# Node-update write-back shared among Vector, Scalar and GpSimd, with semaphores merged in the update and attention stages and one reordering in the slice-token loop

A Trainium2 kernel in raw Bass, reviewed for correctness before it was run.

## The reference

~~~python
import numpy as np
import jax
import jax.numpy as jnp
def _softmax(x, axis=-1):
    return jax.nn.softmax(x, axis=axis)
def _gelu(x):
    return jax.nn.gelu(x, approximate=True)
def _silu(x):
    return jax.nn.silu(x)
def _sigmoid(x):
    return jax.nn.sigmoid(x)
def _layernorm(x, axis=-1, eps=1e-05):
    m = jnp.mean(x, axis=axis, keepdims=True)
    v = jnp.var(x, axis=axis, keepdims=True)
    return (x - m) / jnp.sqrt(v + eps)
def _scatter_add(tgt, idx, src, axis=0):
    return tgt.at[idx].add(src)
def _segment_sum(src, seg, n):
    return jax.ops.segment_sum(src, seg, n)
kernel_name = 'mk_gps_d1_gnn_r8_cb3bcf'
def setup_inputs(seed: int=0):
    np.random.seed(seed)
    _w = jnp.asarray
    def _rec_inputs():
        import jax
        import jax.numpy as jnp
        _gk = jax.random.key(seed)
        x = -0.0006008 + 1.001 * jax.random.normal(jax.random.fold_in(_gk, 1), (6250, 256), jnp.float32)
        src = jax.random.randint(jax.random.fold_in(_gk, 2), (100000,), 0, 6250, jnp.int32)
        dst = jnp.minimum((6250 * jax.random.uniform(jax.random.fold_in(_gk, 3), (100000,)) ** 2.0).astype(jnp.int32), 49999)
        _o = jnp.argsort(dst, stable=True)
        src = src[_o]
        dst = dst[_o]
        edge_attr_20 = jax.random.uniform(jax.random.fold_in(_gk, 11), (100000, 20), jnp.float32, 0.0, 1)
        return (x, src, dst, edge_attr_20)
    x, src, dst, edge_attr_20 = _rec_inputs()
    def _L0_gnn_setup():
        import jax, jax.numpy as jnp
        import numpy as np
        N, E, HDIM, NG = (1250, 40000, 256, 20)
        BN_EPS = 1e-05
        key = jax.random.key(seed)
        ks = jax.random.split(key, 12)
        inp = {'x': jax.random.normal(ks[0], (N, HDIM), dtype=jnp.float32), 'rbf': jax.random.uniform(ks[1], (E, NG), dtype=jnp.float32), 'ei': jax.random.randint(ks[2], (2, E), 0, N, dtype=jnp.int64), 'Wf1': jax.random.normal(ks[3], (NG, HDIM), dtype=jnp.float32) / np.sqrt(NG), 'bf1': jnp.zeros((HDIM,), dtype=jnp.float32), 'Wf2': jax.random.normal(ks[4], (HDIM, HDIM), dtype=jnp.float32) / np.sqrt(HDIM), 'bf2': jnp.zeros((HDIM,), dtype=jnp.float32), 'Wu1': jax.random.normal(ks[5], (HDIM, HDIM), dtype=jnp.float32) / np.sqrt(HDIM), 'bu1': jnp.zeros((HDIM,), dtype=jnp.float32), 'Wu2': jax.random.normal(ks[6], (HDIM, HDIM), dtype=jnp.float32) / np.sqrt(HDIM), 'bu2': jnp.zeros((HDIM,), dtype=jnp.float32), 'gamma': jnp.ones((HDIM,), dtype=jnp.float32), 'beta': jnp.zeros((HDIM,), dtype=jnp.float32)}
        return inp
    _L0_gnn_all = _L0_gnn_setup()
    _L0_gnn_in = {k: v for k, v in _L0_gnn_all.items() if k in ('Wf1', 'bf1', 'Wf2', 'bf2', 'Wu1', 'bu1', 'Wu2', 'bu2', 'gamma', 'beta')}
    del _L0_gnn_all
    def _L0_mix_setup():
        import jax, jax.numpy as jnp
        import numpy as np
        B, N, C, H = (8, 2048, 256, 8)
        D = C // H
        GH = C // 4
        key = jax.random.key(seed)
        ks = jax.random.split(key, 6)
        s = 0.02
        return {'x': jax.random.normal(ks[0], (B, N, C), dtype=jnp.float32), 'Wqkv': jax.random.normal(ks[1], (C, 3 * C), dtype=jnp.float32) * s, 'Wproj': jax.random.normal(ks[2], (C, C), dtype=jnp.float32) * s, 'bproj': jnp.zeros((C,), dtype=jnp.float32), 'ln_g': jnp.ones((C,), dtype=jnp.float32), 'ln_b': jnp.zeros((C,), dtype=jnp.float32), 'Wg1': jax.random.normal(ks[3], (C, GH), dtype=jnp.float32) * s, 'bg1': jnp.zeros((GH,), dtype=jnp.float32), 'Wg2': jax.random.normal(ks[4], (GH, C), dtype=jnp.float32) * s, 'bg2': jnp.zeros((C,), dtype=jnp.float32)}
    _L0_mix_all = _L0_mix_setup()
    _L0_mix_in = {k: v for k, v in _L0_mix_all.items() if k in ('Wqkv', 'Wproj', 'bproj', 'ln_g', 'ln_b', 'Wg1', 'bg1', 'Wg2', 'bg2')}
    del _L0_mix_all
    def _L0_ffn_setup():
        import jax, jax.numpy as jnp
        import numpy as np
        DIM = 256
        H = 8
        D = 64
        G = 64
        INNER = H * D
        SCALE = D ** (-0.5)
        key = jax.random.key(seed)
        ks = jax.random.split(key, 12)
        B, N = (4, 2048)
        x = jax.random.normal(ks[0], (B, N, DIM), dtype=jnp.float32)
        s = lambda fan_in: 1.0 / np.sqrt(fan_in)
        W_fx = jax.random.normal(ks[1], (DIM, INNER), dtype=jnp.float32) * s(DIM)
        b_fx = jnp.zeros((INNER,), dtype=jnp.float32)
        W_x = jax.random.normal(ks[2], (DIM, INNER), dtype=jnp.float32) * s(DIM)
        b_x = jnp.zeros((INNER,), dtype=jnp.float32)
        A = jax.random.normal(ks[3], (G, D), dtype=jnp.float32)
        Q, _ = jnp.linalg.qr(A.T)
        W_slice = Q[:, :G].astype(jnp.float32)
        b_slice = jnp.zeros((G,), dtype=jnp.float32)
        W_q = jax.random.normal(ks[4], (D, D), dtype=jnp.float32) * s(D)
        W_k = jax.random.normal(ks[5], (D, D), dtype=jnp.float32) * s(D)
        W_v = jax.random.normal(ks[6], (D, D), dtype=jnp.float32) * s(D)
        W_out = jax.random.normal(ks[7], (INNER, DIM), dtype=jnp.float32) * s(INNER)
        b_out = jnp.zeros((DIM,), dtype=jnp.float32)
        temperature = jnp.ones((1, H, 1, 1), dtype=jnp.float32) * 0.5
        return {'x': x, 'W_fx': W_fx, 'b_fx': b_fx, 'W_x': W_x, 'b_x': b_x, 'W_slice': W_slice, 'b_slice': b_slice, 'W_q': W_q, 'W_k': W_k, 'W_v': W_v, 'W_out': W_out, 'b_out': b_out, 'temperature': temperature}
    _L0_ffn_all = _L0_ffn_setup()
    _L0_ffn_in = {k: v for k, v in _L0_ffn_all.items() if k in ('W_fx', 'b_fx', 'W_x', 'b_x', 'W_slice', 'b_slice', 'W_q', 'W_k', 'W_v', 'W_out', 'b_out', 'temperature')}
    del _L0_ffn_all
    return {'x': x, 'src': src, 'dst': dst, 'edge_attr_20': edge_attr_20, 'L0_gnn_Wf1': _L0_gnn_in['Wf1'], 'L0_gnn_bf1': _L0_gnn_in['bf1'], 'L0_gnn_Wf2': _L0_gnn_in['Wf2'], 'L0_gnn_bf2': _L0_gnn_in['bf2'], 'L0_gnn_Wu1': _L0_gnn_in['Wu1'], 'L0_gnn_bu1': _L0_gnn_in['bu1'], 'L0_gnn_Wu2': _L0_gnn_in['Wu2'], 'L0_gnn_bu2': _L0_gnn_in['bu2'], 'L0_gnn_gamma': _L0_gnn_in['gamma'], 'L0_gnn_beta': _L0_gnn_in['beta'], 'L0_mix_Wqkv': _L0_mix_in['Wqkv'], 'L0_mix_Wproj': _L0_mix_in['Wproj'], 'L0_mix_bproj': _L0_mix_in['bproj'], 'L0_mix_ln_g': _L0_mix_in['ln_g'], 'L0_mix_ln_b': _L0_mix_in['ln_b'], 'L0_mix_Wg1': _L0_mix_in['Wg1'], 'L0_mix_bg1': _L0_mix_in['bg1'], 'L0_mix_Wg2': _L0_mix_in['Wg2'], 'L0_mix_bg2': _L0_mix_in['bg2'], 'L0_ffn_W_fx': _L0_ffn_in['W_fx'], 'L0_ffn_b_fx': _L0_ffn_in['b_fx'], 'L0_ffn_W_x': _L0_ffn_in['W_x'], 'L0_ffn_b_x': _L0_ffn_in['b_x'], 'L0_ffn_W_slice': _L0_ffn_in['W_slice'], 'L0_ffn_b_slice': _L0_ffn_in['b_slice'], 'L0_ffn_W_q': _L0_ffn_in['W_q'], 'L0_ffn_W_k': _L0_ffn_in['W_k'], 'L0_ffn_W_v': _L0_ffn_in['W_v'], 'L0_ffn_W_out': _L0_ffn_in['W_out'], 'L0_ffn_b_out': _L0_ffn_in['b_out'], 'L0_ffn_temperature': _L0_ffn_in['temperature']}
def reference(x, src, dst, edge_attr_20, L0_gnn_Wf1, L0_gnn_bf1, L0_gnn_Wf2, L0_gnn_bf2, L0_gnn_Wu1, L0_gnn_bu1, L0_gnn_Wu2, L0_gnn_bu2, L0_gnn_gamma, L0_gnn_beta, L0_mix_Wqkv, L0_mix_Wproj, L0_mix_bproj, L0_mix_ln_g, L0_mix_ln_b, L0_mix_Wg1, L0_mix_bg1, L0_mix_Wg2, L0_mix_bg2, L0_ffn_W_fx, L0_ffn_b_fx, L0_ffn_W_x, L0_ffn_b_x, L0_ffn_W_slice, L0_ffn_b_slice, L0_ffn_W_q, L0_ffn_W_k, L0_ffn_W_v, L0_ffn_W_out, L0_ffn_b_out, L0_ffn_temperature):
    import jax
    import jax.numpy as jnp
    def _L0_gnn_ref(x, rbf, Wf1, bf1, Wf2, bf2, Wu1, bu1, Wu2, bu2, gamma, beta, ei):
        import jax, jax.numpy as jnp
        import numpy as np
        N, E, HDIM, NG = (1250, 40000, 256, 20)
        BN_EPS = 1e-05
        row, col = (ei[0], ei[1])
        filt = jax.nn.silu(rbf @ Wf1 + bf1) @ Wf2 + bf2
        msg = x[col] * filt
        agg = jax.ops.segment_sum(msg, row, num_segments=x.shape[0])
        h = jax.nn.silu(agg @ Wu1 + bu1) @ Wu2 + bu2
        mean = jnp.mean(h, axis=0)
        var = jnp.mean(jnp.square(h - mean), axis=0)
        bn = gamma * (h - mean) * jax.lax.rsqrt(var + BN_EPS) + beta
        return x + bn
    def _L0_mix_ref(x, Wqkv, Wproj, bproj, ln_g, ln_b, Wg1, bg1, Wg2, bg2):
        import jax, jax.numpy as jnp
        import numpy as np
        B, N, C, H = (8, 2048, 256, 8)
        D = C // H
        GH = C // 4
        b, n, c = x.shape
        h, d = (H, D)
        qkv = (x @ Wqkv).reshape(b, n, 3, h, d)
        q, k, v = (qkv[:, :, 0], qkv[:, :, 1], qkv[:, :, 2])
        k = jax.nn.softmax(k, axis=1)
        context = jnp.einsum('bnhd,bnhv->bhdv', k, v)
        out = jnp.einsum('bnhd,bhdv->bnhv', q, context).reshape(b, n, c)
        mu = jnp.mean(x, axis=-1, keepdims=True)
        var = jnp.var(x, axis=-1, keepdims=True)
        xn = (x - mu) * jax.lax.rsqrt(var + 1e-05) * ln_g + ln_b
        hgate = jax.nn.gelu(xn @ Wg1 + bg1, approximate=False)
        gate = jax.nn.sigmoid(hgate @ Wg2 + bg2)
        return out * gate @ Wproj + bproj
    def _L0_ffn_ref(x, W_fx, b_fx, W_x, b_x, W_slice, b_slice, W_q, W_k, W_v, W_out, b_out, temperature):
        import jax, jax.numpy as jnp
        import numpy as np
        DIM = 256
        H = 8
        D = 64
        G = 64
        INNER = H * D
        SCALE = D ** (-0.5)
        B, N, _ = x.shape
        fx_mid = (x @ W_fx + b_fx).reshape(B, N, H, D).transpose(0, 2, 1, 3)
        x_mid = (x @ W_x + b_x).reshape(B, N, H, D).transpose(0, 2, 1, 3)
        temp = jnp.clip(temperature, 0.1, 5.0)
        slice_weights = jax.nn.softmax((x_mid @ W_slice + b_slice) / temp, axis=-1)
        slice_norm = slice_weights.sum(axis=2)
        slice_token = jnp.einsum('bhnc,bhng->bhgc', fx_mid, slice_weights)
        slice_token = slice_token / (slice_norm[..., None] + 1e-05)
        q = slice_token @ W_q
        k = slice_token @ W_k
        v = slice_token @ W_v
        attn = jax.nn.softmax(jnp.einsum('bhgc,bhkc->bhgk', q, k) * SCALE, axis=-1)
        out_slice = jnp.einsum('bhgk,bhkc->bhgc', attn, v)
        out_x = jnp.einsum('bhgc,bhng->bhnc', out_slice, slice_weights)
        out_x = out_x.transpose(0, 2, 1, 3).reshape(B, N, INNER)
        return out_x @ W_out + b_out
    edge_index = jnp.stack([src, dst])
    xn = _layernorm(x, axis=-1)
    x = x + _L0_gnn_ref(xn, edge_attr_20, L0_gnn_Wf1, L0_gnn_bf1, L0_gnn_Wf2, L0_gnn_bf2, L0_gnn_Wu1, L0_gnn_bu1, L0_gnn_Wu2, L0_gnn_bu2, L0_gnn_gamma, L0_gnn_beta, edge_index) + _L0_mix_ref(xn[None], L0_mix_Wqkv, L0_mix_Wproj, L0_mix_bproj, L0_mix_ln_g, L0_mix_ln_b, L0_mix_Wg1, L0_mix_bg1, L0_mix_Wg2, L0_mix_bg2)[0]
    x = x + _L0_ffn_ref(_layernorm(x, axis=-1)[None], L0_ffn_W_fx, L0_ffn_b_fx, L0_ffn_W_x, L0_ffn_b_x, L0_ffn_W_slice, L0_ffn_b_slice, L0_ffn_W_q, L0_ffn_W_k, L0_ffn_W_v, L0_ffn_W_out, L0_ffn_b_out, L0_ffn_temperature)[0]
    return x
_drawn_inputs = setup_inputs
def setup_inputs(seed=0):
    import zlib
    import numpy as np
    out = dict(_drawn_inputs(seed))
    spreads = {'L0_gnn_bf1': (0.0, 0.568),
     'L0_gnn_bf2': (0.0, 0.292),
     'L0_gnn_bu1': (0.0, 2.0),
     'L0_gnn_bu2': (0.0, 2.0),
     'L0_gnn_gamma': (1.0, 0.6),
     'L0_gnn_beta': (0.0, 0.8),
     'L0_mix_bproj': (0.0, 0.8),
     'L0_mix_ln_g': (1.0, 0.6),
     'L0_mix_ln_b': (0.0, 0.8),
     'L0_mix_bg1': (0.0, 0.8),
     'L0_mix_bg2': (0.0, 0.8),
     'L0_ffn_b_fx': (0.0, 0.562),
     'L0_ffn_b_x': (0.0, 2.0),
     'L0_ffn_b_slice': (0.0, 2.0),
     'L0_ffn_b_out': (0.0, 0.8),
     'L0_ffn_temperature': (0.5, 0.6)}
    factors = {'L0_mix_Wqkv': 8.0,
     'L0_mix_Wproj': 8.0,
     'L0_mix_Wg1': 8.0,
     'L0_mix_Wg2': 8.0,
     'L0_ffn_W_x': 23.668,
     'L0_ffn_W_slice': 24.134,
     'L0_ffn_W_q': 22.761,
     'L0_ffn_W_k': 22.462,
     'L0_ffn_W_fx': 2.892}
    for name, (base, spread) in spreads.items():
        noise = np.random.default_rng([zlib.crc32(name.encode()), seed]).standard_normal(out[name].shape)
        drawn = base * np.exp(spread * noise) if base else spread * noise
        out[name] = jnp.asarray(drawn.astype(out[name].dtype))
    for name, factor in factors.items():
        out[name] = (out[name] * factor).astype(out[name].dtype)
    return out
~~~

## The kernel before

This version passed the check below.

Parts that the change does not touch are left out, as marked.

~~~python
from contextlib import ExitStack
import concourse.bass as bass
from concourse import mybir
from concourse.alu_op_type import AluOpType as ALU
F32 = mybir.dt.float32
F32R = mybir.dt.float32r
I32 = mybir.dt.int32
I16 = mybir.dt.int16
U8 = mybir.dt.uint8
ACT = mybir.ActivationFunctionType
X = mybir.AxisListType.X
ds = bass.ds
P = 128
NODES, C = 6250, 256
CB = C // P
NT = -(-NODES // P)
TAIL = NODES - (NT - 1) * P
NPAD = NT * P
GT = 7
NG = NT // GT
GC = GT * P
HC = GC // 2
EDGES, EF = 100000, 20
ET = 8
EC = ET * P
NCH = 2 * -(-EDGES // (2 * EC))
EPAD = NCH * EC
TRASH = NODES
PAD_SRC = NODES + P
ROWS = -(-(PAD_SRC + 1) // P) * P
CLEARS = 8
HALF_RANGE = 63
TABLES = 4
FIRST_EXP = 127 + HALF_RANGE
SUM_STEPS = 3
X_PARTS = (0, 1, 3, 5)
ATTR_HIGH = ((0, 20), (40, 104))
ATTR_LOW = (64, 84)
LOW_ROWS = slice(64, 64 + 2 * EF)
ID_BYTES = 3 * EC
FAR = 255.0
PAIRS = ET // 2
PC = 2 * P
NW = NCH * PAIRS
HALF = P // 2
MH, MD = 8, 32
GH = C // 4
FH, FD, FG = 8, 64, 64
HG = FH * FG
HGB = HG // P
EPS = 1e-5
BIAS_ROWS = P
LOW_ROW = 32
XW = C + 2
# ... lines 55 to 82 left out
MOMENT_STEPS = 7
# ... lines 84 to 103 left out
def opening(nc, sem, sb, g):
# ... lines 105 to 148 left out
    FILL_ZEROS, FILL_SQUARES, FILL_IDENT, FILL_COLS, FILL_SRC = 1, 3, 4, 7, 8
    OFFSET_STEPS = 2
    ALL_WEIGHTS = 16 * (len(g.weights) - 1) + 32 * len(g.biases)
# ... lines 152 to 170 left out
    WIN_ENDS, WIN_BASES = 4, 5
# ... lines 172 to 175 left out
    with nc.Block() as block:
# ... lines 177 to 240 left out
        def _(pool):
            G = nc.gpsimd
# ... lines 243 to 260 left out
        def _(pe):
            T = nc.tensor
# ... lines 263 to 325 left out
        def _(act):
            A = nc.scalar
# ... lines 328 to 408 left out
        def _(dve):
            V = nc.vector
# ... lines 411 to 636 left out
PLACES = 4 * 14
AT_STORE, AT_LOAD = 0, 4
AT_HIDDEN = (6, 8)
AT_SUM = (12, 13, 14, 15)
AT_GATE = (24, 28, 32, 36)
AT_QUERY = (26, 30, 34, 38)
AT_PROJ = (42, 45, 48, 51)
K_PER, T_PER = 10, 4
AT_WEIGHTS = 2
def edge_loads(g):
# ... lines 647 to 651 left out
    HE = EC // 2
# ... lines 653 to 667 left out
def messages_and_attention(nc, sem, sb, g):
    HE = EC // 2
# ... lines 670 to 686 left out
    FOLD_DONE = 2 + CB
# ... lines 688 to 734 left out
    with nc.Block() as block:
# ... lines 736 to 790 left out
        def _(pool):
            def gather(c, j):
                pool.wait_ge(gath_copied, PAIRS * c + j + 1)
                for t in range(2):
                    n = ET * c + 2 * j + t
                    nc.gpsimd.indirect_dma_start(
                        gathered[:, j, t, :], None, g.xhl_dram,
                        bass.IndirectOffsetOnAxis(ap=g.dst_all[:, n:n + 1], axis=0)).then_inc(wide_in, 16)
                pool.wait_ge(wide_in, 32 * (PAIRS * c + j + 1))
                for t in range(2):
                    n = ET * c + 2 * j + t
# ... lines 802 to 805 left out
            def scatter(c, j):
                pool.wait_ge(out_ready, PAIRS * c + j + 1)
                pool.wait_ge(sum_ready, PAIRS * c + j + 1)
                for t in range(2 * j, 2 * j + 2):
                    k = table_of(c, t)
                    before = added_by(k, c, t) - 1
                    if is_first(c) and t < TABLES:
                        pool.wait_ge(g.table_clear[k], 16 * CLEARS)
                    else:
                        pool.wait_ge(added[k], 16 * before)
                    nc.gpsimd.indirect_dma_start(
                        g.sums_dram[k], bass.IndirectOffsetOnAxis(ap=out_idx[:, ET * c + t:ET * c + t + 1], axis=0),
# ... lines 818 to 834 left out
            for k in range(TABLES):
                pool.wait_ge(added[k], 16 * added_by(k, NCH - 1, ET - TABLES + k))
        @block.tensor
        def _(pe):
            T = nc.tensor
# ... lines 840 to 957 left out
        def _(act):
            A = nc.scalar
# ... lines 960 to 964 left out
            def copy_sums(c, p, j):
                act.wait_ge(sum_made, PAIRS * c + j + 1)
                if not (isinstance(c, int) and c < 2):
                    for t in range(2 * j, 2 * j + 2):
                        k = table_of(c - 2, t)
                        act.wait_ge(added[k], 16 * added_by(k, c - 2, t))
                A.activation(summed[p][:, ds(2 * j, 2), :], sps[:, :, 0:XW], ACT.Copy).then_inc(sum_ready, 1)
            def high_attr(i, p):
                c = 2 * i + p
                act.wait_ge(attr_in[p], 16 * i + 16)
                if not is_first(i):
                    act.wait_ge(hid_made, 4 * (c - 1))
                A.activation(attr_parts[:, p, :], attr[:, p, :], ACT.Copy).then_inc(attr_rounded, 1)
            def high_half(c, j):
                act.wait_ge(msg_ready, PAIRS * c + j + 1)
                A.activation(msg_high[:, j % 2, :, 0:C], msg[:, j % 2, :, :], ACT.Copy).then_inc(high_ready, 1)
            def copy_rows(c, j):
                act.wait_ge(gath_made, PAIRS * c + j + 1)
                if not is_first(c):
                    act.wait_ge(msg_ready, PAIRS * (c - 1) + j + 1)
                A.activation(gathered[:, j, :, :], gps[:].rearrange("p (t c) -> p t c", c=C),
                             ACT.Copy).then_inc(gath_copied, 1)
            def chunk(i, p, last, work):
                c = 2 * i + p
# ... lines 989 to 1027 left out
        def _(dve):
            V = nc.vector
            def low_attr(c, p):
                dve.wait_ge(attr_rounded, c + 1)
                V.tensor_tensor(attr_parts[LOW_ROWS, p, :], attr[LOW_ROWS, p, :],
                                attr_parts[LOW_ROWS, p, :].bitcast(F32), ALU.subtract).then_inc(attr_ready, 1)
            def indicate(i, p, j):
                c = 2 * i + p
# ... lines 1036 to 1041 left out
            def low_half(c, j):
                dve.wait_ge(high_ready, PAIRS * c + j + 1)
                V.tensor_tensor(msg_low[:, j % 2, :, 0:C], msg[:, j % 2, :, :], msg_high[:, j % 2, :, 0:C].bitcast(F32),
                                ALU.subtract).then_inc(low_ready, 1)
            def equal(i, p, j):
                c = 2 * i + p
# ... lines 1048 to 1054 left out
            def out_rows(c, p, j):
                dve.wait_ge(sum_ready, PAIRS * c + j + 1)
                here = ds(c * ET + 2 * j, 2)
                V.scalar_tensor_tensor(out=redirect[:, j % 2, :], in0=summed[p][:, ds(2 * j, 2), C], scalar=g.first_limit[:, 0:1],
                                       in1=g.to_trash[:, here], op0=ALU.is_gt, op1=ALU.mult).then_inc(redirected, 1)
                dve.wait_ge(redirected, PAIRS * c + j + 1)
                V.tensor_tensor(out_idx[:, here], redirect[:, j % 2, :], g.src_f[:, here], ALU.add).then_inc(out_ready, 1)
            def message(c, j):
                dve.wait_ge(gath_copied, PAIRS * c + j + 1)
# ... lines 1064 to 1087 left out
            def output(s, place):
# ... lines 1089 to 1112 left out
                if place - 1 in AT_PROJ:
# ... lines 1114 to 1118 left out
                    V.tensor_tensor(res[:, here, :], bankK[:, 0:len(tiles) * C].rearrange("p (t c) -> p t c", c=C),
                                    res[:, here, :], ALU.add).then_inc(res_ready, 1)
                    dve.wait_ge(res_ready, 4 * s + k + 1)
                    dve.sem_inc(k_free, 1)
# ... lines 1123 to 1145 left out
UT = 4
UNIT_SIZES = [2] + [UT] * 11 + [3]
UNITS = len(UNIT_SIZES)
UNIT_AT = [sum(UNIT_SIZES[:u]) for u in range(UNITS)]
UC = UT * P
SETS = 4
def unit_tiles(u):
    return range(UNIT_AT[u], UNIT_AT[u] + UNIT_SIZES[u])
def unit_pairs(u):
    tiles = unit_tiles(u)
    return [tiles[i:i + 2] for i in range(0, len(tiles), 2)]
def unit_nodes(u):
    return min(UNIT_SIZES[u] * P, NODES - UNIT_AT[u] * P)
def update_nodes(nc, sem, sb, g):
# ... lines 1160 to 1169 left out
    root = sem("u_root")
    slice_in = g.slice_in
    m = g.mom
    weights = g.update_weights
    weights_in = g.update_in
    res_in = sem("u_res_in")
    parts_in = g.rows_in
    two_ready, late_ready, agg_ready = sem("u_two_ready"), sem("u_late_ready"), sem("u_agg_ready")
    turned, turn_high, turn_low = sem("u_turned"), sem("u_turn_high"), sem("u_turn_low")
    wu_high, wu_low = sem("u_wu_high"), sem("u_wu_low")
    hid_made, hid_ready = sem("u_hid_made"), sem("u_hid_ready")
    hid_rounded, hid_lowered = sem("u_hid_rounded"), sem("u_hid_lowered")
    h_made, h_ready = sem("u_h_made"), sem("u_h_ready")
    stats = sem("u_stats")
    chain = sem("u_chain")
    norm_ready = sem("u_norm_ready")
    back_made, back_ready = sem("u_back_made"), sem("u_back_ready")
    part = [sb(f"part{p}", [P, TABLES, UT, C], F32) for p in range(2)]
    part += [g.res[:, k * TABLES * UT:(k + 1) * TABLES * UT, :].rearrange("p (k t) c -> p k t c", k=TABLES)
# ... lines 1189 to 1198 left out
    sd = sb("bn_sd", [P, CB], F32)
    scale = sb("bn_scale", [P, CB], F32)
    shift = sb("bn_shift", [P, CB], F32)
    w_logit = hT[:, 0, NPAD - CB * HG:NPAD].rearrange("p (b n) -> p b n", b=CB)
    FOLD_HEADS, FOLD_ROW, FOLD_SPREAD = 1, 3, 6
    turn = [g.ps[0], g.ps[1]]
    ups = [g.ps[2], g.ps[3]]
    hps = [g.ps[4], g.ps[5]]
    bps = g.ps[4:8]
    PAIRS_BEFORE = [sum(len(unit_pairs(v)) for v in range(u)) for u in range(UNITS + 1)]
    FOLD_BIAS = 6
    heads = lambda ap: ap.rearrange("p (h n) -> p h n", h=FH)
    wide = lambda ap, n: ap.unsqueeze(2).to_broadcast([n, FH, FG])
    def size(u):
        return len(unit_tiles(u)) * P
    def cols_of(u):
        return ds(UNIT_AT[u] * P, size(u))
    def pair_cols(k, tiles):
        return ds(2 * k * P, len(tiles) * P)
    def by_block(bank, tiles):
        return bank[:, 0:len(tiles) * C].rearrange("p (t f n) -> p f t n", f=CB, n=P)
    def by_tile(ap):
        return ap.rearrange("p f (t n) -> p f t n", n=P)
    with nc.Block() as block:
        @block.sync
        def _(sp):
            def load(u, k):
                n = len(unit_tiles(u))
                sp.dma_start(part[u % SETS][:, k, 0:n, :], split_rows(g.sums_dram[k], UNIT_AT[u], n))\
                  .then_inc(parts_in[u % SETS], 16)
            for u in range(UNITS):
                if u >= SETS:
                    sp.wait_ge(agg_ready, u - SETS + 1)
                for k in range(1, TABLES):
                    load(u, k)
                if u >= SETS:
                    sp.wait_ge(turned, PAIRS_BEFORE[u - SETS + 1])
                load(u, 0)
            parts_end = (SETS - 2) * TABLES * UT
            sp.dma_start(g.res[:, parts_end:NT, :], split_rows(g.res_dram, parts_end, NT - parts_end)).then_inc(res_in, 16)
            for k in range(2, SETS):
                last = (UNITS - 1 - k) // SETS * SETS + k
                sp.wait_ge(agg_ready, last + 1)
                sp.wait_ge(turned, PAIRS_BEFORE[last + 1])
                t0 = (k - 2) * TABLES * UT
                sp.dma_start(g.res[:, t0:t0 + TABLES * UT, :], split_rows(g.res_dram, t0, TABLES * UT)).then_inc(res_in, 16)
        @block.tensor
        def _(pe):
            def turn_sums(u):
                pe.wait_ge(agg_ready, u + 1)
                for k, tiles in enumerate(unit_pairs(u)):
                    if u:
                        pe.wait_ge(turn_low, min(PAIRS_BEFORE[u - 1] + k + 1, PAIRS_BEFORE[u]))
                    for i, t in enumerate(tiles):
                        for b in range(CB):
# ... lines 1254 to 1256 left out
            def hidden(u):
                pe.wait_ge(turn_low, PAIRS_BEFORE[u + 1])
                n = size(u)
                for f in range(CB):
# ... lines 1261 to 1280 left out
            def fold_heads():
                pe.wait_ge(slice_in, 16 * len(g.slice_weights))
                for b in range(CB):
                    for h in range(FH):
# ... lines 1285 to 1290 left out
                    mm = nc.tensor.matmul(g.ps[6][0:1, ds(h * FG, FG)], b_x[:, h:h + 1], w_slice[:], start=True, stop=True)
                mm.then_inc(folded, 1)
            def spread_row():
                for b in range(CB):
                    nc.tensor.matmul(g.ps[7][:], minus_mean[:], w_logit[:, b, :], start=b == 0, stop=False)
                pe.wait_ge(fold, FOLD_BIAS)
                nc.tensor.matmul(g.ps[7][:], mean_row[:], bias[:], start=False, stop=True).then_inc(folded, 1)
            fold_heads()
            turn_sums(0)
            pe.wait_ge(wu_low, 2)
            for u in range(UNITS):
                hidden(u)
                if u + 1 < UNITS:
                    turn_sums(u + 1)
                if u:
                    nodes(u - 1)
                if u == FOLD_ROW:
                    fold_row()
                if u == FOLD_SPREAD:
                    spread_row()
            nodes(UNITS - 1)
            pe.wait_ge(h_ready, CB * UNITS)
            pe.wait_ge(logit_w, 2 * CB)
            for u in range(UNITS):
                pe.wait_ge(norm_ready, CB * (u + 1))
                for k, tiles in enumerate(unit_pairs(u)):
                    n = PAIRS_BEFORE[u] + k
                    if n >= 4:
                        pe.wait_ge(back_ready, n - 3)
                    for i, t in enumerate(tiles):
                        for f in range(CB):
                            mm = nc.tensor.transpose(bps[n % 4][:, ds((i * CB + f) * P, P)],
                                                     hT[:, f, ds(t * P, P)], g.ident[:])
                    mm.then_inc(back_made, 1)
        @block.scalar
        def _(act):
            A = nc.scalar
            def high_sums(u):
                if u:
                    act.wait_ge(hid_made, CB * u)
                for k, tiles in enumerate(unit_pairs(u)):
                    act.wait_ge(turned, PAIRS_BEFORE[u] + k + 1)
                    A.activation(by_tile(agg_high[:, :, pair_cols(k, tiles)]), by_block(turn[k], tiles),
                                 ACT.Copy).then_inc(turn_high, 1)
            def silu(u, f):
                act.wait_ge(hid_made, CB * u + f + 1)
# ... lines 1337 to 1340 left out
            def round_hidden(u, f):
# ... lines 1342 to 1344 left out
                A.activation(hid_high[u % 2][:, f, 0:size(u)], hidT[u % 2][:, f, 0:size(u)],
                             ACT.Copy).then_inc(hid_rounded, 1)
            def copy_h(u, f):
                act.wait_ge(h_made, CB * u + f + 1)
                A.activation(hT[:, f, cols_of(u)], hps[f][:, 0:size(u)], ACT.Identity,
                             bias=g.bu2[:, f:f + 1]).then_inc(h_ready, 1)
            act.wait_ge(weights_in, 16 * len(weights))
            high_sums(0)
            for u in range(UNITS):
# ... lines 1354 to 1358 left out
                    high_sums(u + 1)
                if u:
                    copy_h(u - 1, 0)
                    copy_h(u - 1, 1)
            for f in range(CB):
                copy_h(UNITS - 1, f)
            act.wait_ge(chain, 3)
            A.activation(sd[:], sd[:], ACT.Sqrt).then_inc(chain, 1)
            act.wait_ge(chain, 8)
            for u in range(UNITS):
                for f in range(CB):
                    cols = hT[:, f, cols_of(u)]
                    A.activation(cols, cols, ACT.Identity, bias=shift[:, f:f + 1],
                                 scale=scale[:, f:f + 1]).then_inc(norm_ready, 1)
            act.wait_ge(step, MOMENT_STEPS)
            A.activation(m.rstd[:], m.rstd[:], ACT.Sqrt).then_inc(root, 1)
        @block.gpsimd
        def _(pool):
            G = nc.gpsimd
            def late_sums(u):
                pool.wait_ge(parts_in[u % SETS], g.rows_loaded[u % SETS] + 64 * (u // SETS + 1))
                c, d = (part[u % SETS][:, k, 0:len(unit_tiles(u)), :] for k in (2, 3))
                G.tensor_tensor(c, c, d, ALU.add).then_inc(late_ready, 1)
            def low_hidden(u, f):
                pool.wait_ge(hid_rounded, CB * u + f + 1)
                here = slice(0, size(u))
                G.tensor_tensor(hid_low[u % 2][:, f, here], hidT[u % 2][:, f, here],
                                hid_high[u % 2][:, f, here].bitcast(F32), ALU.subtract).then_inc(hid_lowered, 1)
            for u in range(3):
                late_sums(u)
            for u in range(UNITS):
                for f in range(CB):
                    low_hidden(u, f)
                if u + 3 < UNITS:
                    late_sums(u + 3)
        @block.vector
        def _(dve):
            V = nc.vector
            def gather_sums(u):
                dve.wait_ge(parts_in[u % SETS], g.rows_loaded[u % SETS] + 64 * (u // SETS + 1))
                a, b, c = (part[u % SETS][:, k, 0:len(unit_tiles(u)), :] for k in range(3))
                V.tensor_tensor(a, a, b, ALU.add).then_inc(two_ready, 1)
                dve.wait_ge(two_ready, u + 1)
                dve.wait_ge(late_ready, u + 1)
                V.tensor_tensor(a, a, c, ALU.add).then_inc(agg_ready, 1)
            def low_sums(u):
                for k, tiles in enumerate(unit_pairs(u)):
                    dve.wait_ge(turn_high, PAIRS_BEFORE[u] + k + 1)
                    cols = pair_cols(k, tiles)
                    V.tensor_tensor(by_tile(agg_low[:, :, cols]), by_block(turn[k], tiles),
                                    by_tile(agg_high[:, :, cols].bitcast(F32)), ALU.subtract).then_inc(turn_low, 1)
            def node_stats(u, f):
                dve.wait_ge(h_ready, CB * u + f + 1)
                V.bn_stats(raw[:, f, u, :], hT[:, f, ds(UNIT_AT[u] * P, unit_nodes(u))]).then_inc(stats, 1)
            def fold_heads():
                dve.wait_ge(fold, 4)
# ... lines 1415 to 1429 left out
                    V.tensor_tensor(w_logit[:, b, :], w_logit[:, b, :], g.ps[7][:], ALU.add).then_inc(logit_w, 1)
                dve.wait_ge(logit_w, 2 * CB)
                V.tensor_copy(g.logit_high[:], w_logit).then_inc(logit_w, 1)
                dve.wait_ge(logit_w, 2 * CB + 1)
                V.tensor_tensor(g.logit_low[:], w_logit, g.logit_high[:].bitcast(F32), ALU.subtract)
            V.memset(mean_row[:], 1.0 / C).then_inc(fold, 1)
            V.memset(minus_mean[:], -1.0 / C).then_inc(fold, 1)
            dve.wait_ge(weights_in, 16 * len(weights))
            for k, (w_f, high, low) in enumerate(((g.wu1, wu1h, wu1l), (g.wu2, wu2h, wu2l))):
                V.tensor_copy(high[:], w_f[:]).then_inc(wu_high, 1)
                dve.wait_ge(wu_high, k + 1)
                V.tensor_tensor(low[:], w_f[:], high[:].bitcast(F32), ALU.subtract).then_inc(wu_low, 1)
            dve.wait_ge(slice_in, 16 * len(g.slice_weights))
            V.tensor_scalar(temp[:], temp[:], 0.1, 5.0, ALU.max, ALU.min).then_inc(fold, 1)
            dve.wait_ge(fold, 3)
            V.reciprocal(inv_temp[:], temp[:]).then_inc(fold, 1)
            gather_sums(0)
            low_sums(0)
            gather_sums(1)
            for u in range(UNITS):
                if u + 2 < UNITS:
# ... lines 1451 to 1462 left out
            for f in range(CB):
                node_stats(UNITS - 1, f)
            dve.wait_ge(stats, CB * UNITS)
            for f in range(CB):
                V.bn_aggr(mv[:, f, :], raw[:, f, :, :]).then_inc(chain, 1)
            dve.wait_ge(chain, 2)
            V.tensor_scalar(sd[:], mv[:, :, 1], EPS, None, ALU.add).then_inc(chain, 1)
            dve.wait_ge(chain, 4)
            V.reciprocal(sd[:], sd[:]).then_inc(chain, 1)
            dve.wait_ge(chain, 5)
            V.tensor_tensor(scale[:], g.gamma[:], sd[:], ALU.mult).then_inc(chain, 1)
            dve.wait_ge(chain, 6)
            V.tensor_tensor(shift[:], mv[:, :, 0], scale[:], ALU.mult).then_inc(chain, 1)
            dve.wait_ge(chain, 7)
            V.tensor_tensor(shift[:], g.beta[:], shift[:], ALU.subtract).then_inc(chain, 1)
            dve.wait_ge(res_in, 48)
            for u in range(UNITS):
                for k, tiles in enumerate(unit_pairs(u)):
                    n = PAIRS_BEFORE[u] + k
                    dve.wait_ge(back_made, n + 1)
                    here = g.res[:, tiles[0]:tiles[-1] + 1, :]
                    V.tensor_tensor(here, bps[n % 4][:, 0:len(tiles) * C].rearrange("p (t c) -> p t c", c=C),
                                    here, ALU.add).then_inc(back_ready, 1)
                    dve.wait_ge(back_ready, n + 1)
                    for t in tiles:
                        V.bn_stats(m.raw[:, t, :], g.res[:, t, :]).then_inc(row_stats, 1)
            dve.wait_ge(row_stats, NT)
            combine_moments(nc, dve, m, 0, NT, step, 0)
            dve.wait_ge(root, 1)
            V.reciprocal(m.rstd[:], m.rstd[:]).then_inc(step, 1)
            dve.wait_ge(step, MOMENT_STEPS + 1)
            V.scalar_tensor_tensor(out=m.mean[:], in0=m.mean[:], scalar=-1.0, in1=m.rstd[:], op0=ALU.mult,
                                   op1=ALU.mult).then_inc(step, 1)
            dve.wait_ge(step, MOMENT_STEPS + 2)
            V.tensor_scalar(m.mean[:], m.mean[:], 1.0, None, ALU.add)
def token_sums(g):
    return [g.ps[4 + q // 2][:, ds(q % 2 * C, C)] for q in range(HGB)]
def slice_tokens(nc, sem, sb, g):
    RING = 4
    LAG = 2
# ... lines 1503 to 1535 left out
    def is_before(t, bound):
        return isinstance(t, int) and t < bound
    def exists(t):
        return not (isinstance(t, int) and t >= NT)
    def over_tiles(eng, step):
# ... lines 1541 to 1548 left out
    with nc.Block() as block:
# ... lines 1550 to 1555 left out
        def _(pe):
# ... lines 1557 to 1563 left out
            def logits(t, r):
                bank = lps[r][:]
                pe.wait_ge(xT_low, t + 1)
                if not is_before(t, RING):
                    pe.wait_ge(w_ready, t - RING + 1)
                for b in range(CB):
                    for k, (x, y) in enumerate(((xTh, g.logit_high), (xTh, g.logit_low), (xTl, g.logit_high))):
# ... lines 1571 to 1607 left out
        def _(act):
            A = nc.scalar
            def copy_xT(t, r):
                act.wait_ge(turned, t + 1)
                A.activation(xTh[r % 2][:], blocks(tps[:, 0:C]), ACT.Copy).then_inc(xT_high, 1)
            def expo(t, r):
                act.wait_ge(shifted, t + 1)
                A.activation(lps[r][:], lps[r][:], ACT.Exp).then_inc(exp_ready, 1)
            def normalise(t, r):
                if not is_before(t, RING):
                    act.wait_ge(x_low, t - RING + 1)
                A.activation(x2[r][:], g.res[:, t, :], ACT.Identity, bias=m.mean[:, ds(t, 1)],
                             scale=m.rstd[:, ds(t, 1)]).then_inc(x2_ready, 1)
            def copy_w(t):
                act.wait_ge(w_turned, t + 1)
                A.activation(g.wT[:, :, ds(t * P, P)], wps[:].rearrange("p (q n) -> p q n", q=HGB),
                             ACT.Copy).then_inc(wT_ready, 1)
            def round_both(t, r):
                act.wait_ge(x2_ready, t + 1)
                if is_known(t, NT - 1):
                    act.wait_ge(tok_made, t - 1)
                A.activation(x2h[r % 2][:], x2[r][:], ACT.Copy).then_inc(x_high, 1)
                act.wait_ge(w_ready, t + 1)
                for k in range(2):
                    cols = ds(k * HG // 2, HG // 2)
                    A.activation(wh[r % 2][:, cols], ex[r][:, cols], ACT.Copy).then_inc(w_high, 1)
            def step(t, r):
                if not is_before(t, LAG):
                    copy_w(t - LAG)
                if exists(t + 1):
                    copy_xT(t + 1, (r + 1) % RING)
                expo(t, r)
                if not is_before(t, 1):
                    round_both(t - 1, (r - 1) % RING)
                if exists(t + 2):
                    normalise(t + 2, (r + 2) % RING)
            normalise(0, 0)
            normalise(1, 1)
            copy_xT(0, 0)
            over_tiles(act, step)
            round_both(NT - 1, (NT - 1) % RING)
            for t in range(NT - LAG, NT):
                copy_w(t)
        @block.gpsimd
        def _(pool):
            G = nc.gpsimd
            def low_halves(t, r):
                pool.wait_ge(x_high, t + 1)
                G.tensor_tensor(x2l[r % 2][:], x2[r][:], x2h[r % 2][:].bitcast(F32), ALU.subtract).then_inc(x_low, 1)
                for k in range(2):
                    cols = ds(k * HG // 2, HG // 2)
                    pool.wait_ge(w_high, 2 * t + k + 1)
                    G.tensor_tensor(wl[r % 2][:, cols], ex[r][:, cols], wh[r % 2][:, cols].bitcast(F32),
                                    ALU.subtract).then_inc(w_low, 1)
            def step(t, r):
                if not is_before(t, 1):
# ... lines 1664 to 1667 left out
        def _(dve):
            V = nc.vector
            def low_xT(t, r):
                dve.wait_ge(xT_high, t + 1)
                V.tensor_tensor(xTl[r % 2][:], blocks(tps[:, 0:C]), xTh[r % 2][:].bitcast(F32),
                                ALU.subtract).then_inc(xT_low, 1)
            def shift(t, r):
                dve.wait_ge(logit_made, t + 1)
# ... lines 1676 to 1703 left out
def slice_attention(nc, sem, sb, g):
# ... lines 1705 to 1718 left out
    vT = sb("vT", [FD, HG], F32)
    flat = lambda ap: ap.rearrange("p k c -> p (k c)")
    at, atT = flat(g.wide_weights[0:FG, 5:7, :]), flat(g.m_out[0:FG, 2:4, :])
    neg = sb("neg", [FG, FH], F32)
    tot = sb("a_tot", [FG, FH], F32)
    loaded = g.late_in
    vec = sem("i_vec")
    mat = sem("i_mat")
    act_done = sem("i_act")
    out_in = sem("i_out_in")
    eighth = sb("eighth", [BIAS_ROWS, P], F32R)
    acc = token_sums(g)
    WEIGHTS_IN = 16 * len(g.late_weights)
    TURNED, SHARED, FX, Q, K, V_MADE, LOGITS = range(1, 8)
    OUT_HEADS = LOGITS + FH // 2
    TURNED_BACK = OUT_HEADS + 1
    heads = lambda ap: ap.rearrange("p (h n) -> p h n", h=FH)
    wide = lambda ap, n: ap.unsqueeze(2).to_broadcast([n, FH, FG])
    def out_pair(k):
        if k < HGB // 2:
            return tok[0:FG, 2 * k:2 * k + 2, 0:C]
        return tokT[0:FG, k - HGB // 2, :].rearrange("p (h n) -> p h n", h=2)
    def product_bank(k):
        return g.ps[(0, 1, 2, 3)[k]]
    def out_bank(q):
        return g.ps[5 + q // 2]
    with nc.Block() as block:
        @block.sync
        def _(sp):
            sp.dma_start(w_out[:], w["ffn_W_out"].rearrange("(h d) n -> d h n", h=FH)).then_inc(out_in, 16)
        @block.vector
        def _(dve):
            V = nc.vector
            V.memset(ones[:], 1.0).then_inc(vec, 1)
            V.tensor_scalar(eighth[:], g.ones2[:].bitcast(F32), 1.0 / FH, None, ALU.mult).then_inc(vec, 1)
            V.tensor_reduce(sums[:, 0:2], g.ps[4][:].rearrange("p (q c) -> p q c", c=C), X, ALU.add).then_inc(vec, 1)
            dve.wait_ge(summed, 2)
            dve.wait_ge(vec, 3)
            V.tensor_scalar(mean[:], sums[:], 1.0 / C, None, ALU.mult).then_inc(vec, 1)
# ... lines 1758 to 1767 left out
            V.tensor_copy(tokT[:, 1, :], g.ps[1][:]).then_inc(vec, 1)
            dve.wait_ge(loaded, WEIGHTS_IN)
            dve.wait_ge(mat, SHARED)
            V.tensor_tensor(heads(shared_bias[:]), heads(g.ps[4][0:FD, :]), wide(g.b_fxT[:], FD),
# ... lines 1772 to 1795 left out
        def _(act):
            A = nc.scalar
            for q in range(2):
                A.activation(tokT[:, 0, ds(q * C, C)], acc[2 + q], ACT.Copy, accum_out=sums[:, 2 + q:3 + q]).then_inc(summed, 1)
            act.wait_ge(mat, TURNED)
            A.activation(tokT[:, 0, :], g.ps[0][:], ACT.Copy).then_inc(act_done, 1)
            act.wait_ge(mat, V_MADE)
            A.activation(vT[:], g.ps[1][0:FD, :], ACT.Copy).then_inc(act_done, 1)
            act.wait_ge(vec, 18)
            A.activation(at, at, ACT.Exp, scale=float(FD) ** -0.5).then_inc(act_done, 1)
            for k in range(FH // 2):
                act.wait_ge(mat, LOGITS + k + 1)
                A.activation(out_pair(k), product_bank(k)[0:FG, :].rearrange("p (h n) -> p h n", h=2),
                             ACT.Copy).then_inc(act_done, 1)
        @block.tensor
        def _(pe):
            T = nc.tensor
# ... lines 1813 to 1819 left out
            T.matmul(g.ps[4][0:FD, :], ones[:], share[:], start=True, stop=True).then_inc(mat, 1)
            pe.wait_ge(loaded, WEIGHTS_IN)
            pe.wait_ge(vec, 12)
            pe.wait_ge(act_done, 1)
# ... lines 1824 to 1829 left out
            pe.wait_ge(vec, 14)
            T.matmul(g.ps[5][0:FD, :], g.w_q, fxT[:], start=True, stop=True).then_inc(mat, 1)
            T.matmul(g.ps[6][0:FD, :], g.w_k, fxT[:], start=True, stop=True).then_inc(mat, 1)
            T.matmul(g.ps[1][0:FD, :], g.w_v, fxT[:], start=True, stop=True).then_inc(mat, 1)
            pe.wait_ge(vec, 16)
            for h in range(FH):
                mm = T.matmul(g.ps[7][0:FG, ds(h * FG, FG)], qT[:, ds(h * FG, FG)], kT[:, ds(h * FG, FG)],
                              start=True, stop=True)
            mm.then_inc(mat, 1)
            pe.wait_ge(out_in, 16)
            pe.wait_ge(act_done, 2)
            for k in range(FH // 2):
                for h in (2 * k, 2 * k + 1):
                    mm = T.matmul(product_bank(k)[0:FG, ds(h % 2 * C, C)], vT[:, ds(h * FG, FG)], w_out[:, h, :],
                                  start=True, stop=True)
                mm.then_inc(mat, 1)
            for q in range(HGB):
                T.matmul(out_bank(q)[:, ds(q % 2 * C, C)], eighth[:], g.b_out[:], start=q % 2 == 0, stop=False,
                         skip_group_check=True)
# ... lines 1849 to 1861 left out
def slice_output(nc, sem, sb, g):
# ... lines 1863 to 1873 left out
    with nc.Block() as block:
# ... lines 1875 to 1890 left out
        def _(act):
            for u in range(NT):
                if u >= 2:
                    act.wait_ge(multiplied, u - 1)
                nc.scalar.activation(w_high[u % 2][:], g.wT[:, :, ds(u * P, P)], ACT.Copy).then_inc(high_ready, 1)
        @block.vector
        def _(dve):
            nc.vector.tensor_copy(m_high[:], g.m_out[:]).then_inc(m_ready, 1)
            dve.wait_ge(m_ready, 1)
            nc.vector.tensor_tensor(m_low[:], g.m_out[:], m_high[:].bitcast(F32), ALU.subtract).then_inc(m_ready, 1)
            def low(u):
                dve.wait_ge(high_ready, u + 1)
                if u >= 2:
                    dve.wait_ge(multiplied, u - 1)
                nc.vector.tensor_tensor(w_low[u % 2][:], g.wT[:, :, ds(u * P, P)], w_high[u % 2][:].bitcast(F32),
                                        ALU.subtract).then_inc(low_ready, 1)
            def add(k):
                n = min(2, NT - 2 * k)
# ... lines 1909 to 1919 left out
        def _(sp):
            done = 0
            whole = NT - 1
            for t0 in range(0, whole, 8):
                sp.wait_ge(ready, t0 // 2 + 4)
                sp.dma_start(split_rows(g.out_dram, t0, 8), g.res[:, t0:t0 + 8, :]).then_inc(stored, 16)
                done += 16
            sp.wait_ge(ready, -(-NT // 2))
            sp.dma_start(g.out_dram[whole * P:NODES, :], g.res[0:TAIL, whole, :]).then_inc(stored, 16)
            sp.wait_ge(stored, done + 16)
def gps_layer(nc, w, x, attr_rows, src_rows, src_cols, dst_cols, dst_rows, out):
    with ExitStack() as ctx:
        def sem(name):
            return ctx.enter_context(nc.semaphore(name))
        def sb(name, shape, dt):
            return ctx.enter_context(nc.sbuf_tensor(name, shape, dt))
        def scoped(stage, *args):
            with ExitStack() as inner:
                stage(nc, sem, lambda *a: inner.enter_context(nc.sbuf_tensor(*a)), *args)
# ... lines 1939 to 1941 left out
        g.xhl_dram = nc.dram_tensor("xn_halves", [2 * NPAD, C], F32).ap()
        g.rows_in = [sem(f"rows_in{k}") for k in range(len(X_PARTS))]
        g.rows_loaded = [16, 16, 16, 32]
        g.res_dram = nc.dram_tensor("res_rows", [NPAD, C], F32).ap()
        g.ids_dram = nc.dram_tensor("id_rows", [NCH, ID_BYTES], U8).ap()
        g.r2_dram = nc.dram_tensor("gate_scale", [NPAD], F32).ap()
        g.ends_dram = nc.dram_tensor("window_ends", [2, NW], F32).ap()
        g.sums_dram = [nc.dram_tensor(f"sums{k}", [ROWS, C], F32).ap() for k in range(TABLES)]
        ps = {b: ctx.enter_context(nc.psum_tensor(f"bank{b}", [P, 512], F32)) for b in range(4)}
        g.pair = ctx.enter_context(nc.psum_tensor("pair", [P, 2, 512], F32))
        ps.update({b: ctx.enter_context(nc.psum_tensor(f"bank{b}", [P, 512], F32)) for b in (6, 7)})
# ... lines 1953 to 1961 left out
        with ExitStack() as mixing:
            sb_mix = lambda *a: mixing.enter_context(nc.sbuf_tensor(*a))
# ... lines 1964 to 1999 left out
        with ExitStack() as late:
            sb_late = lambda *a: late.enter_context(nc.sbuf_tensor(*a))
# ... lines 2002 to 2007 left out
def kernel(**inputs):
# ... lines 2009 to 2033 left out
    declare = lambda name, v: nc.dram_tensor(name, v.shape, mybir.dt.from_np(v.dtype), kind="ExternalInput").ap()
# ... lines 2035 to 2037 left out
    out = nc.dram_tensor("out", (NODES, C), F32, kind="ExternalOutput").ap()
# ... lines 2039 to 2042 left out
~~~

## The change

The final residual pass of `update_nodes` is limited by VectorE, so every third pair of tiles leaves it. ScalarE copies that pair's transposed rows from PSUM into the idle `part` buffers, and GpSimd adds them to `g.res`. VectorE takes the row statistics two pairs later. Two semaphores are freed for the new handshakes by merging `wu_high` with `wu_low` and by counting the `w_out` load on `g.late_in`. In `slice_tokens`, ScalarE normalises two tiles ahead before it rounds the previous tile.

~~~diff
--- before.py
+++ after.py
@@ -1175,9 +1175,9 @@
     res_in = sem("u_res_in")
     parts_in = g.rows_in
     two_ready, late_ready, agg_ready = sem("u_two_ready"), sem("u_late_ready"), sem("u_agg_ready")
     turned, turn_high, turn_low = sem("u_turned"), sem("u_turn_high"), sem("u_turn_low")
-    wu_high, wu_low = sem("u_wu_high"), sem("u_wu_low")
+    wu_parts = sem("u_wu_parts")
     hid_made, hid_ready = sem("u_hid_made"), sem("u_hid_ready")
     hid_rounded, hid_lowered = sem("u_hid_rounded"), sem("u_hid_lowered")
     h_made, h_ready = sem("u_h_made"), sem("u_h_ready")
     stats = sem("u_stats")
@@ -1204,8 +1204,10 @@
     turn = [g.ps[0], g.ps[1]]
     ups = [g.ps[2], g.ps[3]]
     hps = [g.ps[4], g.ps[5]]
     bps = g.ps[4:8]
+    copied, pooled = sem("u_copied"), sem("u_pooled")
+    spare = [part[p][:, 0, 0:2, :] for p in range(2)]
     PAIRS_BEFORE = [sum(len(unit_pairs(v)) for v in range(u)) for u in range(UNITS + 1)]
     FOLD_BIAS = 6
     heads = lambda ap: ap.rearrange("p (h n) -> p h n", h=FH)
     wide = lambda ap, n: ap.unsqueeze(2).to_broadcast([n, FH, FG])
@@ -1218,8 +1220,12 @@
     def by_block(bank, tiles):
         return bank[:, 0:len(tiles) * C].rearrange("p (t f n) -> p f t n", f=CB, n=P)
     def by_tile(ap):
         return ap.rearrange("p f (t n) -> p f t n", n=P)
+    def by_pool(n):
+        return n % 3 == 2
+    def pooled_before(n):
+        return n // 3
     with nc.Block() as block:
         @block.sync
         def _(sp):
             def load(u, k):
@@ -1296,9 +1302,9 @@
                 pe.wait_ge(fold, FOLD_BIAS)
                 nc.tensor.matmul(g.ps[7][:], mean_row[:], bias[:], start=False, stop=True).then_inc(folded, 1)
             fold_heads()
             turn_sums(0)
-            pe.wait_ge(wu_low, 2)
+            pe.wait_ge(wu_parts, 4)
             for u in range(UNITS):
                 hidden(u)
                 if u + 1 < UNITS:
                     turn_sums(u + 1)
@@ -1314,10 +1320,12 @@
             for u in range(UNITS):
                 pe.wait_ge(norm_ready, CB * (u + 1))
                 for k, tiles in enumerate(unit_pairs(u)):
                     n = PAIRS_BEFORE[u] + k
-                    if n >= 4:
-                        pe.wait_ge(back_ready, n - 3)
+                    if n >= 4 and by_pool(n - 4):
+                        pe.wait_ge(copied, pooled_before(n - 4) + 1)
+                    elif n >= 4:
+                        pe.wait_ge(back_ready, n - 4 - pooled_before(n - 4) + 1)
                     for i, t in enumerate(tiles):
                         for f in range(CB):
                             mm = nc.tensor.transpose(bps[n % 4][:, ds((i * CB + f) * P, P)],
                                                      hT[:, f, ds(t * P, P)], g.ident[:])
@@ -1364,13 +1372,27 @@
                 copy_h(UNITS - 1, f)
             act.wait_ge(chain, 3)
             A.activation(sd[:], sd[:], ACT.Sqrt).then_inc(chain, 1)
             act.wait_ge(chain, 8)
+            def copy_rows(u):
+                for k, tiles in enumerate(unit_pairs(u)):
+                    n = PAIRS_BEFORE[u] + k
+                    if by_pool(n):
+                        i = pooled_before(n)
+                        act.wait_ge(back_made, n + 1)
+                        if i >= 2:
+                            act.wait_ge(pooled, i - 1)
+                        A.activation(spare[i % 2][:, 0:len(tiles), :],
+                                     bps[n % 4][:, 0:len(tiles) * C].rearrange("p (t c) -> p t c", c=C),
+                                     ACT.Copy).then_inc(copied, 1)
             for u in range(UNITS):
                 for f in range(CB):
                     cols = hT[:, f, cols_of(u)]
                     A.activation(cols, cols, ACT.Identity, bias=shift[:, f:f + 1],
                                  scale=scale[:, f:f + 1]).then_inc(norm_ready, 1)
+                if u:
+                    copy_rows(u - 1)
+            copy_rows(UNITS - 1)
             act.wait_ge(step, MOMENT_STEPS)
             A.activation(m.rstd[:], m.rstd[:], ACT.Sqrt).then_inc(root, 1)
         @block.gpsimd
         def _(pool):
@@ -1390,8 +1412,17 @@
                 for f in range(CB):
                     low_hidden(u, f)
                 if u + 3 < UNITS:
                     late_sums(u + 3)
+            pool.wait_ge(res_in, 48)
+            for u in range(UNITS):
+                for k, tiles in enumerate(unit_pairs(u)):
+                    n = PAIRS_BEFORE[u] + k
+                    if by_pool(n):
+                        i = pooled_before(n)
+                        pool.wait_ge(copied, i + 1)
+                        here = g.res[:, tiles[0]:tiles[-1] + 1, :]
+                        G.tensor_tensor(here, spare[i % 2][:, 0:len(tiles), :], here, ALU.add).then_inc(pooled, 1)
         @block.vector
         def _(dve):
             V = nc.vector
             def gather_sums(u):
@@ -1435,11 +1466,11 @@
             V.memset(mean_row[:], 1.0 / C).then_inc(fold, 1)
             V.memset(minus_mean[:], -1.0 / C).then_inc(fold, 1)
             dve.wait_ge(weights_in, 16 * len(weights))
             for k, (w_f, high, low) in enumerate(((g.wu1, wu1h, wu1l), (g.wu2, wu2h, wu2l))):
-                V.tensor_copy(high[:], w_f[:]).then_inc(wu_high, 1)
-                dve.wait_ge(wu_high, k + 1)
-                V.tensor_tensor(low[:], w_f[:], high[:].bitcast(F32), ALU.subtract).then_inc(wu_low, 1)
+                V.tensor_copy(high[:], w_f[:]).then_inc(wu_parts, 1)
+                dve.wait_ge(wu_parts, 2 * k + 1)
+                V.tensor_tensor(low[:], w_f[:], high[:].bitcast(F32), ALU.subtract).then_inc(wu_parts, 1)
             dve.wait_ge(slice_in, 16 * len(g.slice_weights))
             V.tensor_scalar(temp[:], temp[:], 0.1, 5.0, ALU.max, ALU.min).then_inc(fold, 1)
             dve.wait_ge(fold, 3)
             V.reciprocal(inv_temp[:], temp[:]).then_inc(fold, 1)
@@ -1475,18 +1506,28 @@
             V.tensor_tensor(shift[:], mv[:, :, 0], scale[:], ALU.mult).then_inc(chain, 1)
             dve.wait_ge(chain, 7)
             V.tensor_tensor(shift[:], g.beta[:], shift[:], ALU.subtract).then_inc(chain, 1)
             dve.wait_ge(res_in, 48)
-            for u in range(UNITS):
-                for k, tiles in enumerate(unit_pairs(u)):
-                    n = PAIRS_BEFORE[u] + k
+            def rows_stats(tiles):
+                for t in tiles:
+                    V.bn_stats(m.raw[:, t, :], g.res[:, t, :]).then_inc(row_stats, 1)
+            def pooled_stats(n, tiles):
+                dve.wait_ge(pooled, pooled_before(n) + 1)
+                rows_stats(tiles)
+            all_pairs = [tiles for u in range(UNITS) for tiles in unit_pairs(u)]
+            for n, tiles in enumerate(all_pairs):
+                if not by_pool(n):
                     dve.wait_ge(back_made, n + 1)
                     here = g.res[:, tiles[0]:tiles[-1] + 1, :]
                     V.tensor_tensor(here, bps[n % 4][:, 0:len(tiles) * C].rearrange("p (t c) -> p t c", c=C),
                                     here, ALU.add).then_inc(back_ready, 1)
-                    dve.wait_ge(back_ready, n + 1)
-                    for t in tiles:
-                        V.bn_stats(m.raw[:, t, :], g.res[:, t, :]).then_inc(row_stats, 1)
+                    dve.wait_ge(back_ready, n - pooled_before(n) + 1)
+                    rows_stats(tiles)
+                if n >= 2 and by_pool(n - 2):
+                    pooled_stats(n - 2, all_pairs[n - 2])
+            for n in range(len(all_pairs) - 2, len(all_pairs)):
+                if by_pool(n):
+                    pooled_stats(n, all_pairs[n])
             dve.wait_ge(row_stats, NT)
             combine_moments(nc, dve, m, 0, NT, step, 0)
             dve.wait_ge(root, 1)
             V.reciprocal(m.rstd[:], m.rstd[:]).then_inc(step, 1)
@@ -1636,12 +1677,12 @@
                     copy_w(t - LAG)
                 if exists(t + 1):
                     copy_xT(t + 1, (r + 1) % RING)
                 expo(t, r)
+                if exists(t + 2):
+                    normalise(t + 2, (r + 2) % RING)
                 if not is_before(t, 1):
                     round_both(t - 1, (r - 1) % RING)
-                if exists(t + 2):
-                    normalise(t + 2, (r + 2) % RING)
             normalise(0, 0)
             normalise(1, 1)
             copy_xT(0, 0)
             over_tiles(act, step)
@@ -1724,9 +1765,8 @@
     loaded = g.late_in
     vec = sem("i_vec")
     mat = sem("i_mat")
     act_done = sem("i_act")
-    out_in = sem("i_out_in")
     eighth = sb("eighth", [BIAS_ROWS, P], F32R)
     acc = token_sums(g)
     WEIGHTS_IN = 16 * len(g.late_weights)
     TURNED, SHARED, FX, Q, K, V_MADE, LOGITS = range(1, 8)
@@ -1744,9 +1784,9 @@
         return g.ps[5 + q // 2]
     with nc.Block() as block:
         @block.sync
         def _(sp):
-            sp.dma_start(w_out[:], w["ffn_W_out"].rearrange("(h d) n -> d h n", h=FH)).then_inc(out_in, 16)
+            sp.dma_start(w_out[:], w["ffn_W_out"].rearrange("(h d) n -> d h n", h=FH)).then_inc(loaded, 16)
         @block.vector
         def _(dve):
             V = nc.vector
             V.memset(ones[:], 1.0).then_inc(vec, 1)
@@ -1835,9 +1875,9 @@
             for h in range(FH):
                 mm = T.matmul(g.ps[7][0:FG, ds(h * FG, FG)], qT[:, ds(h * FG, FG)], kT[:, ds(h * FG, FG)],
                               start=True, stop=True)
             mm.then_inc(mat, 1)
-            pe.wait_ge(out_in, 16)
+            pe.wait_ge(loaded, WEIGHTS_IN + 16)
             pe.wait_ge(act_done, 2)
             for k in range(FH // 2):
                 for h in (2 * k, 2 * k + 1):
                     mm = T.matmul(product_bank(k)[0:FG, ds(h % 2 * C, C)], vT[:, ds(h * FG, FG)], w_out[:, h, :],
~~~

## The check

The check is the build for the chip, then a run in the instruction-level simulator with its race detector on. The run must end, and the outputs must be finite and agree with the reference within bounds. The ways it can end:

A. it passes
B. a data race: two accesses to the same memory (SBUF, PSUM or DRAM) that nothing orders, a PSUM bank conflict among them
C. a semaphore race: a wait that different increments can meet, or an increment or clear that is not ordered with a wait and can change what the wait sees
D. deadlock or hang: instructions wait on each other for ever, whether the build finds the cycle, the simulator stops, or the run times out
E. NaN or inf turns up in an output or on the way
F. wrong values: finite, but they differ from the reference by more than the check allows
G. a read of memory that was never written or still holds another tile's data, or an access out of bounds
H. the build refuses the kernel: no space, an operand or instruction that the hardware rules do not allow, or a check of the builder such as low-precision accumulation
I. the chip stops the program with an error

## The review, before the run

**Pair arithmetic.** `UNIT_SIZES` gives 1 + 22 + 2 = 25 pairs, n = 0..24. `by_pool` picks 2, 5, …, 23, which is eight pairs, and `n // 3` is the number of pooled pairs before n. A VectorE pair is therefore number `n - pooled_before(n) + 1` on `back_ready`; n = 3 gives 3, after pairs 0, 1 and 3. VectorE takes pooled statistics at n+2, and the closing loop over 23 and 24 picks up pair 23. All 49 `row_stats` increments occur.

**PSUM banks 4–7.** PE rewrites bank `n % 4` after `copied` if pair n-4 was pooled, otherwise after `back_ready`. For n = 6 that is `copied >= 1`; for n = 7 it is `back_ready >= 3`. Both name the right reader. ACT and VectorE read only after `back_made`. The earlier users of these banks are closed off by `h_ready` and `logit_w`, as before.

**`spare`.** It is `part[0]` and `part[1]`, table 0, tiles 0–1. Their last units are 12 and 9. ACT has already waited on `turned` for both, and PE transposed only after `agg_ready`, so loads, sums and transposes are finished. Reuse is guarded by `act.wait_ge(pooled, i - 1)`, which proves that addition i-2 is done.

**`g.res`.** GpSimd waits for `res_in` 48, the total of three loads, and then for `copied`. VectorE reads those tiles after `pooled`. The operands are all SBUF, fp32 and of equal shape.

**Deadlock.** ACT normalises unit u and then copies unit u-1. PE's transposes of unit u-1 need buffers released by unit u-3. VectorE releases pair n before it waits for pooled pair n-2. No cycle exists.

**`wu_parts`.** VectorE is the only producer. The waits 1 and 3, and PE's 4, each need every increment issued up to that point. Safe.

**`slice_tokens`.** `normalise(t + 2)` waits for `x_low >= t - 1`, that is tile t-2. Its `round_both` ran in the previous step, so GpSimd can proceed. The PE read of that `x2` slot is covered by `copy_xT`'s earlier wait on `turned`. Safe.

**Semaphore and space budget.** Two semaphores are added and two removed, and no new SBUF is allocated.

**`g.late_in`, the place of least trust.** Previously it received only the late-weight loads, so a wait for `WEIGHTS_IN = 16 * len(g.late_weights)` was a wait for the total. Now `w_out` also ends in `.then_inc(loaded, 16)`, and SP issues it at the start of the block with no wait in front.

VectorE's `dve.wait_ge(loaded, WEIGHTS_IN)` and PE's first wait keep the old threshold. With L late weights, up to 16(L+1) can now arrive. The threshold 16L can be met by `w_out` plus L-1 late weights. VectorE would then read `g.b_fxT`, or PE `g.w_q`, without proof that it has landed. PE's later `WEIGHTS_IN + 16` is a total and is sound.

Only a wait for the late weights ahead of the `w_out` issue would order the two groups. None is visible: the waits in `slice_attention` look like the first uses, and SP has none. Sharing a queue is no substitute. The Trainium skill's DMA page says completion is not FIFO per issuing engine and asks for one semaphore per in-flight slot.

In simulated time the late weights have probably landed long before, so values would stay right. A detector that reasons from ordering should still object. The visible code elsewhere avoids this pattern: `rows_in` has a semaphore per part, and `parts_in` is refilled only after `agg_ready`. The remaining doubt is whether hidden lines wait on `late_in` earlier, or whether the block boundary orders DMA completions.

Chances: A 0.31, B 0.04, C 0.57, D 0.02, E 0.01, F 0.01, G 0.01, H 0.02, I 0.01.

Forecast: C

## The result

The version failed with a semaphore race.

~~~text
SemaphoreRace: DVE (I-32153) waits for semaphore $228 late_in >= 80, which can be met by SP (I-31054) (incremented it to 16), SP (I-31055) (incremented it to 32), SP (I-31056) (incremented it to 48), SP (I-31057) (incremented it to 64), SP (I-31058) (incremented it to 80) and also by SP (I-31055) (incremented it to 32), SP (I-31056) (incremented it to 48), SP (I-31057) (incremented it to 64), SP (I-31058) (incremented it to 80), SP (I-32131) (incremented it to 96): on hardware the wait may pass after either.
~~~

## The repair

A later version passed the same check. Against the failing version:

~~~diff
--- before.py
+++ after.py
@@ -1779,18 +1779,19 @@
             return tok[0:FG, 2 * k:2 * k + 2, 0:C]
         return tokT[0:FG, k - HGB // 2, :].rearrange("p (h n) -> p h n", h=2)
     def product_bank(k):
         return g.ps[(0, 1, 2, 3)[k]]
     def out_bank(q):
         return g.ps[5 + q // 2]
     with nc.Block() as block:
         @block.sync
         def _(sp):
+            sp.wait_ge(loaded, WEIGHTS_IN)
             sp.dma_start(w_out[:], w["ffn_W_out"].rearrange("(h d) n -> d h n", h=FH)).then_inc(loaded, 16)
         @block.vector
         def _(dve):
             V = nc.vector
             V.memset(ones[:], 1.0).then_inc(vec, 1)
             V.tensor_scalar(eighth[:], g.ones2[:].bitcast(F32), 1.0 / FH, None, ALU.mult).then_inc(vec, 1)
             V.tensor_reduce(sums[:, 0:2], g.ps[4][:].rearrange("p (q c) -> p q c", c=C), X, ALU.add).then_inc(vec, 1)
             dve.wait_ge(summed, 2)
             dve.wait_ge(vec, 3)
~~~

## Why

**The fault.** The change deletes `out_in` and lets the `w_out` load signal the semaphore of another group of loads:

`sp.dma_start(w_out[:], ...).then_inc(loaded, 16)`

Here `loaded` is `g.late_in`, and `WEIGHTS_IN` is `16 * len(g.late_weights)`. Two visible waits keep that old threshold: `dve.wait_ge(loaded, WEIGHTS_IN)` and PE's first `pe.wait_ge(loaded, WEIGHTS_IN)`. Before the change, `WEIGHTS_IN` was everything the semaphore would receive, so reaching it meant that every late weight had landed. After the change one more load counts towards it, and nothing makes that load come last.

**The arithmetic of the message.** The tool prints `late_in >= 80`, so there are five late weights at 16 each. Its first set is SP I-31054 to I-31058, the five loads that bring the count to 80. Its second set drops I-31054 and ends with I-32131, "incremented it to 96". That sixth increment fits the `w_out` load, the only increment added to this semaphore. Four late loads and `w_out` also make 5 × 16 = 80. The wait on DVE can therefore pass while the load I-31054 is still in flight.

SP issues both groups, but issue order does not order their completions. The waiting instruction I-32153 fits `dve.wait_ge(loaded, WEIGHTS_IN)`, the VectorE wait visible on this semaphore. The operation after it reads `g.b_fxT`, after a further wait on `mat`.

**The repair.** One line is added in front of the load:

`sp.wait_ge(loaded, WEIGHTS_IN)`

When SP waits there, only the five late loads have been issued against the semaphore. Its 80 has one possible source. `w_out` is issued after that, so by the time it can add anything the five have already landed. Every other wait for 80 is then met by the late loads alone. PE's `pe.wait_ge(loaded, WEIGHTS_IN + 16)` is met only by all six, as it was already in the failing version.

This is a cure and not a way to quiet the check, because the load really is held back until the earlier group is complete. The price is that `w_out` can no longer overlap any late load. Keeping a separate `out_in` would remove the ambiguity without that delay, but it takes a semaphore that the change freed for the new handshakes. The version before the change did so and passed, but that semaphore together with the rest of the change is not run.

**What has nothing to do with it.** The repair is the only difference between the failing version and the passing one. The sharing of pairs among VectorE, ScalarE and GpSimd, the merged `wu_parts`, and the moved `normalise` call are unchanged in the version that passed.

**Not settled.** The lines that issue the late loads are left out, so the distance in time between them and `w_out` is unknown. The tool names only the DVE wait. PE's first wait has the same threshold and the same two sets of sources, but no report about it is shown. The failing run gives no comparison of values.

## On a chip

It can do harm on a chip: VectorE or PE may read a late weight that has not fully landed and compute with stale bytes. This rests on the Trainium skill's page "DMA: Bandwidth & Descriptors", which reports stale reads on trn2 when two DMAs in flight share a semaphore. How often it would happen here depends on whether part of a late load is still in flight when the increments of `w_out` begin to arrive, which nothing above shows.

## The review in hindsight

The forecast was right, and for the right cause. The deciding step was to ask of each unchanged wait whether its threshold was still the total: "The threshold 16L can be met by `w_out` plus L-1 late weights." With L = 5 that is the tool's second set.

The review also separated the sound wait, `WEIGHTS_IN + 16`, from the two unsound ones. It said what would cure the fault, "a wait for the late weights ahead of the `w_out` issue", and the repair is that line.

The doubt it left open was whether left-out lines or the block boundary already ordered the two groups. The message settles that they did not. The places it closed as safe, among them the bank hand-over, the reuse of `spare` and `wu_parts`, stand unchanged in the version that passed.

## What to carry to other kernels

When a change moves an increment onto an existing semaphore, list every wait on that semaphore again, the unedited ones included. A wait whose value was the total becomes a partial count, and unless something orders the increments, a partial count does not say which DMA has landed, even if one engine issued them all. Check that the issuing engine is ordered after the old total before it issues the new DMA, for instance by a wait for it or by another wait that follows from it, that every wait on the semaphore is for the new total, or that the new DMA has a semaphore of its own. Here the new wait for the larger sum was sound, because it is the total; the fault was in the unedited waits.
